# A change to a kernel

A Trainium2 kernel in Tile. Each change is traced through the code before it is run; then its result is given, and at the end why.

## The inputs

The reference program's inputs, by name, type and shape:

~~~text
x: float32 [16, 128, 512]
ctx_512: float32 [16, 128, 128]
L0_ffn_gate_weight: float32 [32, 512]
L0_ffn_e_bias: float32 [32]
L0_ffn_w1: float32 [32, 256, 512]
L0_ffn_w2: float32 [32, 512, 256]
L0_ffn_w3: float32 [32, 256, 512]
L0_ffn_shared_w1: float32 [256, 512]
L0_ffn_shared_w2: float32 [512, 256]
L0_ffn_shared_w3: float32 [256, 512]
~~~

## The kernel

This version passes the check below. Parts that the changes do not touch are left out, as marked.

~~~python
from contextlib import ExitStack, nullcontext
import concourse.bass as bass
import concourse.tile as tile
from concourse import mybir
from concourse.bass import ts
from concourse.masks import make_identity
from concourse._compat import with_exitstack
F32 = mybir.dt.float32
F16 = mybir.dt.float16
I32 = mybir.dt.int32
AF = mybir.ActivationFunctionType
ALU = mybir.AluOpType
AX = mybir.AxisListType
PSUM = bass.MemoryType.PSUM
DRAM = bass.MemoryType.DRAM
P = 128
EPS = 1e-5
HD = 16
G = 4
NG = 8
TOPK_GROUP = 4
SCALING = 2.5
LOWEST = -3.4e38
TOPK = 8
NW = 3
ROOM = [704, 660, 640, 628, 616, 608, 604, 600, 596, 584, 580, 560, 544, 540, 540, 536]
ROOM += [528, 520, 512, 512, 508, 500, 496, 492, 488, 480, 480, 472, 464, 460, 448, 440]
CAPS = (
    [704, 672] + [640] * 3 + [608] * 6 + [576] + [544] * 6 + [512] * 7 + [480] * 5 + [448] * 2
)
ORDER = [18, 0, 11, 1, 29, 2, 3, 4]
ORDER += [r for k in range(6) for r in (5 + k, 12 + k)]
ORDER += [*range(19, 29), 30, 31]
BIG = 32768
WARM = 18
FILL = {-1: 4, 0: 3}
# ... lines 37 to 52 left out
):
    nc = tc.nc
    B, S, D = x.shape
    E, _, ND, I = w1.shape
    NI = I // P
    KV = D // HD // G
    NT = B
    NTB = NT // 4
    TB = 512
    GE = E // NG
    begins = [sum(CAPS[r] for r in ORDER[:k]) for k in range(E + 1)]
    begin_of = {r: begins[k] for k, r in enumerate(ORDER)}
    NS = begins[E] // P
    const = ctx.enter_context(tc.tile_pool(name="const", bufs=1))
    xpool = ctx.enter_context(tc.tile_pool(name="xp", bufs=1))
    xnp = ctx.enter_context(tc.tile_pool(name="xnp", bufs=3))
    dram = ctx.enter_context(tc.tile_pool(name="dram", bufs=1, space=DRAM))
    ident = const.tile([P, P], F32, name="ident")
    xs = [xpool.tile([P, D], F32, tag=f"x{b}", name=f"x{b}") for b in range(B)]
    xnT = [
        xpool.tile([P, ND, TB], F32, tag=f"xnT{k}", name=f"xnT{k}") for k in range(NTB)
    ]
    def layernorm_stats(b, mv):
        st = xnp.tile([P, 6], F32, tag="st", name="st")
        nc.vector.bn_stats(st, xs[b])
        nc.vector.bn_aggr(mv[:, b, :], st)
    def layernorm_rstd(mv, rstd, eng):
        n = mv.shape[1]
        ve = xnp.tile([P, B], F32, tag="ve", name="ve")[:, 0:n]
        eng.tensor_scalar(ve, mv[:, :, 1], EPS, None, ALU.add)
        r = xnp.tile([P, B], I32, tag="r", name="r")[:, 0:n]
        eng.tensor_scalar(
            r, ve.bitcast(I32), -0.5, float(0x5F3759DF), ALU.mult, ALU.add
        )
        r = r.bitcast(F32)
        h = xnp.tile([P, B], F32, tag="h", name="h")[:, 0:n]
        for i in range(3):
            to = rstd if i == 2 else r
            if eng is nc.vector:
                eng.scalar_tensor_tensor(h, r, -0.5, r, ALU.mult, ALU.mult)
                eng.tensor_tensor(h, h, ve, ALU.mult)
                eng.scalar_tensor_tensor(to, h, 1.5, r, ALU.add, ALU.mult)
            else:
                eng.tensor_tensor(h, r, r, ALU.mult)
                eng.tensor_tensor(h, h, ve, ALU.mult)
                eng.tensor_scalar(h, h, -0.5, 1.5, ALU.mult, ALU.add)
                eng.tensor_tensor(to, h, r, ALU.mult)
    def normalized_T(b, mv, rstd, dst, ps_tr):
        xn = xnp.tile([P, D], F32, tag="xn", name="xn")
        nc.vector.tensor_scalar(
            xn, xs[b], mv[:, b, 0:1], rstd[:, b : b + 1], ALU.subtract, ALU.mult
        )
        tr = ps_tr.tile([P, ND, P], F32, tag="tr", name="tr")
        for k in range(ND):
            nc.tensor.transpose(tr[:, k, :], xn[:, ts(k, P)], ident)
        nc.scalar.copy(dst, tr)
        return xn
    rc = ctx.enter_context(tc.tile_pool(name="rc", bufs=1))
    fp = ctx.enter_context(tc.tile_pool(name="fp", bufs=2))
    sap = ctx.enter_context(tc.tile_pool(name="sap", bufs=1))
    mv1 = const.tile([P, B, 2], F32, name="mv1")
    rstd1 = const.tile([P, B], F32, name="rstd1")
    mv2 = const.tile([P, B, 2], F32, name="mv2")
    rstd2 = const.tile([P, B], F32, name="rstd2")
    logits = const.tile([P, NT, E], F32, name="logits")
    gw = const.tile([P, ND, E], F32, name="gw")
    eb = const.tile([P, E], F32, name="eb")
    sup = const.tile([P, 2, ND, I], F32, name="sup")
    sdn = const.tile([P, NI, D], F32, name="sdn")
    rows = dram.tile([NT * P, D + E], F32, name="rows")
    not_small = const.tile([1, 1], I32, name="not_small")
    token = const.tile([P, NS], I32, name="token")
    owner = const.tile([P, E], F32, name="owner")
    owner2 = const.tile([P, E - 1], F32, name="owner2")
    order = const.tile([1, E], I32, name="order")
    limit = const.tile([P, E], F32, name="limit")
    more = const.tile([1, 1], I32, name="more")
    def first_rstd(first, n, eng=nc.vector):
        bs = slice(first, first + n)
        layernorm_rstd(mv1[:, bs, :], rstd1[:, bs], eng)
    def iota(shape, pattern, mult, dtype, name, base=0):
        i = ints.tile(shape, I32, tag="i", name="i")
        nc.gpsimd.iota(i, pattern, base=base, channel_multiplier=mult)
        f = rc.tile(shape, dtype, name=name)
        nc.gpsimd.tensor_copy(f, i)
        return f
    def fixed(shape, dtype, name, value):
        t = rc.tile(shape, dtype, name=name)
        nc.gpsimd.memset(t, value)
        return t
    SYNC = mybir.DependencyInfo(mybir.DependencyClass.Sync, mybir.DependencyReason.DATA)
    ORDERED = {
# ... lines 145 to 151 left out
    table = const.tile([P, 1], F32, name="table")
    nc.vector.memset(table, 0.0)
    wz = const.tile([P, P], F32, name="wz")
    nc.vector.memset(wz, 0.0)
    make_identity(nc, ident)
    ints = ctx.enter_context(tc.tile_pool(name="ints", bufs=2))
# ... lines 158 to 165 left out
    before = fixed([P, P], F16, "before", 0.0)
# ... lines 167 to 175 left out
    def second_rstd(first, n, eng=nc.vector):
        bs = slice(first, first + n)
        layernorm_rstd(mv2[:, bs, :], rstd2[:, bs], eng)
    xn2 = {}
    def gate_rows(b, eng):
        xn = xnp.tile([P, D], F32, tag="xn", name="xn")
        eng.tensor_scalar(
            xn, xs[b], mv2[:, b, 0:1], rstd2[:, b : b + 1], ALU.subtract, ALU.mult
        )
        nc.sync.dma_start(rows[ts(b, P), 0:D], xn)
        xn2[b] = xn
    def gate_turn(b, tr, copy=nc.scalar.copy):
        xn = xn2.pop(b)
        for k in range(ND):
            nc.tensor.transpose(tr[:, k, :], xn[:, ts(k, P)], ident)
        copy(xnT[b // 4][:, :, ts(b % 4, P)], tr)
    def gate_logits(b, ps_lg):
        cols = ts(b % 4, P)
        lg = ps_lg.tile([P, 2 * P], F32, tag="lg", name="lg")[:, 0:E]
        for k in range(ND):
            nc.tensor.matmul(
                lg,
                lhsT=xnT[b // 4][:, k, cols],
                rhs=gw[:, k, :],
                start=(k == 0),
                stop=(k == ND - 1),
            )
        nc.vector.tensor_copy(logits[:, b, :], lg)
    acts = [sap.tile([P, NI, TB], F32, name=f"sa{k}") for k in range(NTB)]
    def shared_up(k, i, bank, later, products):
        g, u = bank(), bank()
        sl = fp.tile([P, TB], F32, tag="ssl", name="ssl")
        for w, acc in ((0, g), (1, u)):
            for d in range(ND):
# ... lines 210 to 216 left out
                if d == ND - 1 and w == 0:
                    later.append(lambda: nc.scalar.activation(sl, g, AF.Silu))
                if d == ND - 1 and w == 1:
                    products.append(
# ... lines 221 to 223 left out
    HP = 2 * HD
    NJ = KV // 2
    quarter = [slice(4 * k, 4 * k + 4) for k in range(NTB)]
    def attention_small():
        with ExitStack() as ph:
            kpool = ph.enter_context(tc.tile_pool(name="kp", bufs=1))
            ap2 = ph.enter_context(tc.tile_pool(name="ap2", bufs=2))
            pp = ph.enter_context(tc.tile_pool(name="pp", bufs=5))
            ps_sc = ph.enter_context(tc.tile_pool(name="ps_sc", bufs=2, space=PSUM))
            ps_x = ph.enter_context(tc.tile_pool(name="ps_x", bufs=1, space=PSUM))
            ps_lg = ph.enter_context(tc.tile_pool(name="ps_lg", bufs=1, space=PSUM))
            ps_oT = ph.enter_context(tc.tile_pool(name="ps_oT", bufs=1, space=PSUM))
            qTs, ps, oTs, xqs = {}, {}, {}, {}
            cn = kpool.tile([P, B, KV * HD], F32, name="cn")
            cTs = kpool.tile([P, B, P], F32, name="cTs")
            def load_keys(k, eng):
                eng.dma_start(
                    cTs[:, quarter[k], :], cT[quarter[k]].rearrange("b e t -> e b t")
                )
            def load_values(k, eng):
                eng.dma_start(
                    cn[:, quarter[k], :], c[quarter[k]].rearrange("b t e -> t b e")
                )
            for half, eng in enumerate((nc.sync, nc.scalar)):
                rows_of_half = slice(half * P // 2, (half + 1) * P // 2)
                eng.dma_start(xs[0][rows_of_half], x[0][rows_of_half])
            nc.sync.dma_start(xs[1], x[1])
            load_keys(0, nc.sync)
            for b in range(2, 4):
                nc.sync.dma_start(xs[b], x[b])
            load_values(0, nc.sync)
            for k in range(1, NTB):
                load_keys(k, nc.sync)
                load_values(k, nc.sync)
                for b in range(4 * k, 4 * k + 4):
                    nc.sync.dma_start(xs[b], x[b])
                if k == 1:
                    nc.sync.dma_start(gw, gwT)
# ... lines 262 to 265 left out
            warm = ps_lg.tile([P, 2 * P], F32, tag="lg", name="warm")[:, 0:P]
            def keep_warm(n):
                for _ in range(n):
                    nc.tensor.matmul(warm, lhsT=wz, rhs=wz, start=True, stop=True)
            keep_warm(WARM)
            nc.scalar.activation(table, table, AF.Exp)
            odd = kpool.tile([P, 2], F32, name="odd")
            for i in range(2):
                nc.vector.tensor_reduce(
                    odd[:, i : i + 1],
                    ident.rearrange("p (j i d) -> p i j d", i=2, d=HD)[:, i],
                    AX.XY,
                    ALU.add,
                )
            kzs = [kpool.tile([P, 4, 2, P], F32, name=f"kz{k}") for k in range(2)]
            vas = [kpool.tile([P, 4, KV, HP], F32, name=f"va{k}") for k in range(2)]
            def keys(k):
                for i in range(2):
                    to, of = kzs[k % 2][:, :, i, :], cTs[:, quarter[k], :]
                    if k == 0:
                        nc.scalar.activation(to, of, AF.Copy, scale=odd[:, i : i + 1])
                    else:
                        nc.gpsimd.tensor_scalar(to, of, odd[:, i : i + 1], None, ALU.mult)
            def fixed_values(k, eng):
                eng.memset(vas[k], 0.0)
                eng.memset(vas[k][:, :, :, HD : HD + 1], 1.0)
            def values_of(k):
                (nc.gpsimd.tensor_copy if k else nc.scalar.copy)(
                    vas[k % 2][:, :, :, 0:HD].rearrange("p b k d -> p (b k) d"),
                    cn[:, quarter[k], :].rearrange("p b (k d) -> p (b k) d", d=HD),
                )
            kn = kpool.tile([P, NTB, 4 * KV], F32, name="kn")
            def key_lengths(k):
                sq = kpool.tile([P, 4 * KV, HD], F32, tag="sq", name="sq")
                nc.scalar.activation(
                    sq.rearrange("p k d -> p (k d)"),
                    cn[:, quarter[k], :].rearrange("p b e -> p (b e)"),
                    AF.Square,
                )
                nc.vector.tensor_reduce(kn[:, k, :], sq, AX.X, ALU.add)
            km = kpool.tile([P, 1], F32, name="km")
            kTs = []
            def longest():
                nc.vector.tensor_reduce(km, kn, AX.XY, ALU.max)
            def longest_turned():
                kTs.append(ps_lg.tile([P, 2 * P], F32, tag="lg", name="kT")[0:1, 0:P])
                nc.tensor.transpose(kTs[0], km, ident)
            def compare_lengths():
                kmax = kpool.tile([1, 1], F32, name="kmax")
                nc.vector.tensor_reduce(kmax, kTs[0], AX.X, ALU.max)
                nc.vector.tensor_scalar(
                    not_small, kmax, 75.0**2 * HD / D, None, ALU.is_ge
                )
            def rows_of(b):
                xqs[b] = ap2.tile([P, G, KV, HD], F32, tag="xq", name="xq")
                nc.vector.tensor_scalar(
                    xqs[b].rearrange("p g k d -> p k g d"),
                    xs[b].rearrange("p (k g d) -> p k g d", g=G, d=HD),
                    mv1[:, b, 0:1],
                    rstd1[:, b : b + 1],
                    ALU.subtract,
                    ALU.mult,
                )
            fixed_values(0, nc.vector)
            layernorm_stats(0, mv1)
            first_rstd(0, 1)
            rows_of(0)
            layernorm_stats(1, mv1)
            keys(0)
            values_of(0)
            H = P // 2
            halves = [slice(h * H, (h + 1) * H) for h in range(2)]
            def transposes(*sets):
                x = ps_x.tile([P, 2, 2, 2, P], F32, tag="x", name="x")
                for s, (of, split, _) in enumerate(sets):
                    for k in range(4):
                        for h, rows in enumerate(halves):
                            if split:
                                to = x[:, h, :, s, ts(k, P // 4)]
                                by = ident[rows, rows].rearrange("p (a b) -> p a b", a=2)
                            else:
                                to = x[:, h, k // 2, s, ts(k % 2, H)]
                                by = ident[rows, rows]
                            nc.tensor.matmul(
                                to,
                                lhsT=of[rows, k, :],
                                rhs=by,
                                start=True,
                                stop=True,
                                is_transpose=True,
                                tile_position=(h * H, 0),
                            )
                for s, (_, _, then) in enumerate(sets):
                    then(x[:, :, :, s])
            def queries(b):
                xn = xqs.pop(b).rearrange("p g k d -> p g (k d)")
                def then(x):
                    qTs[b] = ap2.tile([P, 2, 2, P], F32, tag="qT", name="qT")
                    nc.vector.tensor_copy(qTs[b], x)
                return xn, False, then
            def scores(b, i):
                scs = [ps_sc.tile([P, 2, TB], F32, tag="sc", name="sc") for _ in range(NJ // 2)]
                qT = qTs[b].rearrange("p h r s -> p (h r s)")
                for j in range(NJ):
                    rows = slice(j * HP, (j + 1) * HP)
                    nc.tensor.matmul(
                        scs[j // 2][:, j % 2],
                        lhsT=kzs[b // 4 % 2][rows, b % 4, i, :],
                        rhs=qT[rows],
                        start=True,
                        stop=True,
                        tile_position=(j * HP, 0),
                    )
                for j, sc in enumerate(scs):
                    p = pp.tile([P, 2, TB], F32, tag="p", name="p")
                    nc.scalar.activation(p, sc, AF.Exp, scale=1.0 / HD**0.5)
                    ps[b, i, 2 * j], ps[b, i, 2 * j + 1] = p[:, 0], p[:, 1]
            def values(b, i):
                oT = ps_oT.tile([P, TB], F32, tag="oT", name="oT")
# ... lines 385 to 393 left out
                t = ap2.tile([P, G, P], F32, tag="oTs", name="oTs")
# ... lines 395 to 399 left out
            def add(b, i, o):
                ri = ap2.tile([P, NJ, G], F32, tag="ri", name="ri")
                nc.vector.reciprocal(ri, o[:, :, :, HD])
                at = ap2.tile([P, NJ, G, HD], F32, tag="at", name="at")
                nc.vector.tensor_tensor(
                    at,
                    o[:, :, :, 0:HD],
                    ri.unsqueeze(3).to_broadcast([P, NJ, G, HD]),
                    ALU.mult,
                )
                part = xs[b].rearrange("p (j i g d) -> p i j g d", i=2, g=G, d=HD)[:, i]
                nc.gpsimd.tensor_tensor(part, part, at, ALU.add)
            def added(b, i):
                return (
                    oTs.pop((b, i)),
                    True,
                    lambda x: add(b, i, x.rearrange("p h r (g e) -> p (h r) g e", e=HP)),
                )
            def turn_of(b):
                def then(x):
                    nc.scalar.copy(
                        xnT[b // 4][:, :, ts(b % 4, P)].rearrange(
                            "p (r k) (h s) -> p h r k s", r=2, h=2
                        ),
                        x.rearrange("p h r (k s) -> p h r k s", k=2),
                    )
                return xn2.pop(b).rearrange("p (k d) -> p k d", d=P), False, then
            parts_of = {}
            fold = kpool.tile([P, E], F32, name="fold")
            def fold_of():
                nc.vector.tensor_reduce(
                    fold, ident.rearrange("p (k e) -> p e k", e=E), AX.X, ALU.add
                )
            def gate_parts(b):
                lgT = ps_lg.tile([P, 2 * P], F32, tag="lg", name="lgT")
                for k in range(ND):
                    nc.tensor.matmul(
                        lgT[k * E : (k + 1) * E],
                        lhsT=gw[:, k, :],
                        rhs=xnT[b // 4][:, k, ts(b % 4 // 2, 2 * P)],
                        start=True,
                        stop=True,
                        tile_position=(0, k * E),
                    )
                parts_of[b] = ap2.tile([P, 2 * P], F32, tag="lgTs", name="lgTs")
                nc.scalar.copy(parts_of[b], lgT)
            def gate_sums(b):
                t = parts_of.pop(b)
                lg = ps_lg.tile([P, 2 * P], F32, tag="lg", name="lg2")[:, 0 : 2 * E]
                for i in range(2):
                    nc.tensor.matmul(
                        lg[:, ts(i, E)], lhsT=t[:, ts(i, P)], rhs=fold, start=True, stop=True
                    )
                nc.vector.tensor_copy(
                    logits[:, b : b + 2, :], lg.rearrange("p (b e) -> p b e", e=E)
                )
            items = [(b, i) for b in range(B) for i in range(2)]
            N = len(items)
            head, tail = {}, {}
            def at_head(n, f, *a):
                head.setdefault(n, []).append((f, a))
            def at_tail(n, f, *a):
                tail.setdefault(n, []).append((f, a))
            for b in (2, 3):
                at_head(0, layernorm_stats, b, mv1)
            at_tail(0, first_rstd, 1, 3)
            at_tail(0, rows_of, 1)
            at_tail(1, rows_of, 2)
            for b, n in ((4, 1), (5, 1), (6, 2), (7, 2)):
                at_tail(n, layernorm_stats, b, mv1)
            at_head(3, first_rstd, 4, 4, nc.gpsimd)
            for k in range(2, NTB):
                for m in range(4):
                    at_head(8 * k - 10 + m // 2, layernorm_stats, 4 * k + m, mv1)
                at_head(8 * k - 8, first_rstd, 4 * k, 4, nc.gpsimd)
            for b in range(3, B):
                at_head(2 * b - 3, rows_of, b)
            at_head(3, fixed_values, 1, nc.gpsimd)
            at_head(4, keys, 1)
            at_head(5, values_of, 1)
            for k in range(2, NTB):
                at_head(8 * k - 7, keys, k)
                at_head(8 * k - 6, values_of, k)
            for k in range(NTB):
                at_head(17 + k, key_lengths, k)
            at_head(21, longest)
            at_tail(21, longest_turned)
            at_tail(22, compare_lengths)
            turned, parts, sums = {}, {}, {}
            at_head(4, fold_of)
            for first in range(0, 12, 3):
                for b in range(first, first + 3):
                    at_tail(2 * b + 4, layernorm_stats, b, mv2)
                at_head(2 * first + 9, second_rstd, first, 3, nc.gpsimd)
            for b in range(11):
                n = min(2 * b + 13, b + 21)
                turned[n] = b
                at_head(max(n - 3, b + 19 if b > 8 else 0), gate_rows, b, nc.gpsimd)
            at_head(30, gate_rows, 11, nc.gpsimd)
# ... lines 499 to 501 left out
            at_tail(28, layernorm_stats, 12, mv2)
            at_head(30, layernorm_stats, 13, mv2)
            at_head(30, second_rstd, 12, 2, nc.gpsimd)
            at_tail(31, gate_rows, 12, nc.vector)
            transposes(queries(0))
            keep_warm(FILL[-1])
            for n in range(N):
                for f, a in head.get(n, ()):
                    f(*a)
                scores(*items[n])
                if n == 1:
                    transposes(queries(1))
                if n > 0:
                    values(*items[n - 1])
                if n in parts:
                    gate_parts(parts[n])
                sets = []
                if n % 2 == 0 and 0 < n // 2 < B - 1:
                    sets.append(queries(n // 2 + 1))
                if n > 1:
                    sets.append(added(*items[n - 2]))
                if n in turned:
                    sets.append(turn_of(turned[n]))
                if sets:
                    transposes(*sets)
                keep_warm(FILL.get(n, 0))
                if n in sums:
# ... lines 529 to 531 left out
            gu = ps_sc.tile([P, 2, TB], F32, tag="sc", name="gu")
# ... lines 533 to 535 left out
            def filler(n):
                for _ in range(n):
                    next(matmuls)
            transposes(added(*items[N - 2]), turn_of(11))
            values(*items[N - 1])
            gate_sums(8)
            gate_rows(13, nc.vector)
            both = ps_x.tile([P, 2, ND, P], F32, tag="x", name="tr")
            tr, o = both[:, 0], both[:, 1]
            gate_turn(12, tr)
            last = oTs.pop(items[N - 1])
            for g in range(G):
                nc.tensor.transpose(o[:, g], last[:, g, :], ident)
            add(*items[N - 1], o.rearrange("p g (j e) -> p j g e", e=HP))
            gate_turn(13, tr)
            layernorm_stats(14, mv2)
# ... lines 552 to 555 left out
            layernorm_stats(15, mv2)
            second_rstd(14, 2)
            filler(1)
            gate_parts(12)
            filler(2)
            gate_rows(15, nc.vector)
            gate_rows(14, nc.vector)
            gate_sums(12)
            gate_turn(15, tr)
            gate_turn(14, o, nc.vector.tensor_copy)
            filler(1)
            gate_parts(14)
# ... lines 568 to 570 left out
    def attention_general():
        for b in range(B):
            nc.sync.dma_start(xs[b], x[b])
        with ExitStack() as ph:
            ps_tr = ph.enter_context(tc.tile_pool(name="ps_tr", bufs=1, space=PSUM))
            kpool = ph.enter_context(tc.tile_pool(name="kp", bufs=1))
            ap2 = ph.enter_context(tc.tile_pool(name="ap2", bufs=2))
            ap3 = ph.enter_context(tc.tile_pool(name="ap3", bufs=3))
            ps_sc = ph.enter_context(tc.tile_pool(name="ps_sc", bufs=3, space=PSUM))
            ps_pT = ph.enter_context(tc.tile_pool(name="ps_pT", bufs=2, space=PSUM))
            ps_o = ph.enter_context(tc.tile_pool(name="ps_o", bufs=2, space=PSUM))
            NKB = 2
            kbds = []
            for i in range(NKB):
                kb = kpool.tile([P, ND, 2 * G, P], F32, tag=f"kbd{i}", name=f"kbd{i}")
                (nc.gpsimd if i else nc.vector).memset(kb, 0.0)
                kbds.append(kb)
            def load_bd(b):
                src = cT[b].rearrange("(n k d) t -> d k n t", n=ND, k=2)
                for j in range(2 * G):
                    nc.sync.dma_start(
                        kbds[b % NKB][j * HD : (j + 1) * HD, :, j, :], src[:, j // G]
                    )
            load_bd(0)
            for b in range(B):
                layernorm_stats(b, mv1)
            first_rstd(0, B)
            qTs, vas, scs, pTs, os = {}, {}, {}, {}, {}
            def prepare(b):
                if b > 0:
                    load_bd(b)
                cv = ap3.tile([P, KV * HD], F32, tag="cv", name="cv")
                nc.sync.dma_start(cv, c[b])
                va = ap3.tile([P, KV, HD + 1], F32, tag="va", name="va")
                nc.gpsimd.memset(va[:, :, HD : HD + 1], 1.0)
                nc.gpsimd.tensor_copy(
                    va[:, :, 0:HD], cv.rearrange("p (k d) -> p k d", d=HD)
                )
                qT = ap2.tile([P, ND, P], F32, tag="qT", name="qT")
                normalized_T(b, mv1, rstd1, qT, ps_tr)
                qTs[b], vas[b] = qT, va
            def scores(b, k):
                sc = ps_sc.tile([P, G, P], F32, tag="sc", name="sc")
                nc.tensor.matmul(
                    sc,
                    lhsT=qTs[b][:, k // 2, :],
                    rhs=kbds[b % NKB][:, k // 2, (k % 2) * G : (k % 2 + 1) * G, :],
                    start=True,
                    stop=True,
                )
                mx = ap3.tile([P, G], F32, tag="mx", name="mx")
                nc.vector.tensor_reduce(mx, sc, AX.X, ALU.max)
                ex = ap3.tile([P, G, P], F32, tag="ex", name="ex")
                nc.vector.tensor_tensor(
                    ex, sc, mx.unsqueeze(2).to_broadcast([P, G, P]), ALU.subtract
                )
                nc.scalar.activation(ex, ex, AF.Exp, scale=1.0 / HD**0.5)
                scs[b, k] = ex
            def transposed(b, k):
                ex = scs.pop((b, k))
                pp = ps_pT.tile([P, G, P], F32, tag="pp", name="pp")
                for g in range(G):
                    nc.tensor.transpose(pp[:, g, :], ex[:, g, :], ident)
                pT = ap3.tile([P, G, P], F32, tag="pT", name="pT")
                nc.scalar.copy(pT, pp)
                pTs[b, k] = pT
            HK = KV // 2
            def values(b, k):
                pT = pTs.pop((b, k))
                if k % HK == 0:
                    os[b] = ps_o.tile([P, HK, G, HD + 1], F32, tag="o", name="o")
# ... lines 642 to 650 left out
                if k % HK == HK - 1:
                    of = o.rearrange("p k g e -> p (k g) e")
                    ri = ap2.tile([P, HK * G], F32, tag="ri", name="ri")
                    nc.vector.reciprocal(ri, of[:, :, HD])
                    at = ap2.tile([P, HK * G, HD], F32, tag="at", name="at")
                    nc.vector.tensor_tensor(
                        at,
                        of[:, :, 0:HD],
                        ri.unsqueeze(2).to_broadcast([P, HK * G, HD]),
                        ALU.mult,
                    )
                    half = xs[b][:, ts(k // HK, HK * G * HD)]
                    nc.gpsimd.tensor_tensor(
                        half, half, at.rearrange("p h d -> p (h d)"), ALU.add
                    )
            items = [(b, k) for b in range(B) for k in range(KV)]
            prepare(0)
            for i in range(len(items) + 3):
                if i < len(items):
                    b, k = items[i]
                    if k == KV // 2 and b + 1 < B:
                        prepare(b + 1)
                    scores(b, k)
                if 0 <= i - 2 < len(items):
                    transposed(*items[i - 2])
                if 0 <= i - 3 < len(items):
                    values(*items[i - 3])
        with ExitStack() as ph:
            ps_lg = ph.enter_context(tc.tile_pool(name="ps_lg", bufs=1, space=PSUM))
            ps_tr = ph.enter_context(tc.tile_pool(name="ps_tr", bufs=1, space=PSUM))
            for b in range(B):
                layernorm_stats(b, mv2)
            second_rstd(0, B)
            for b in range(B):
                gate_rows(b, nc.vector)
                gate_turn(b, ps_tr.tile([P, ND, P], F32, tag="tr", name="tr"))
                gate_logits(b, ps_lg)
    def all_weights(comb):
        with tc.tile_pool(name="rt", bufs=1) as rt:
            def new(shape, name):
                return rt.tile(shape, F32, tag=name, name=name)
# ... lines 692 to 697 left out
            NQ = NT * NG
# ... lines 699 to 701 left out
            nc.vector.tensor_tensor(
                hi.rearrange("p q a -> p (q a)"), pair[:, :, 0], pair[:, :, 1], ALU.max
            )
            nc.vector.tensor_tensor(
                lo.rearrange("p q a -> p (q a)"), pair[:, :, 0], pair[:, :, 1], ALU.min
            )
            top = new([P, NQ], "top")
            nc.vector.tensor_tensor(top, hi[:, :, 0], hi[:, :, 1], ALU.max)
            s1 = new([P, NQ], "s1")
            nc.vector.tensor_tensor(s1, hi[:, :, 0], hi[:, :, 1], ALU.min)
            s2 = new([P, NQ], "s2")
            nc.vector.tensor_tensor(s2, lo[:, :, 0], lo[:, :, 1], ALU.max)
            nc.vector.tensor_tensor(s1, s1, s2, ALU.max)
            gs = new([P, NT, NG], "gs")
            nc.vector.tensor_tensor(gs.rearrange("p t q -> p (t q)"), top, s1, ALU.add)
# ... lines 717 to 755 left out
    def rest():
        with ExitStack() as ctx:
            keep = ctx.enter_context(tc.tile_pool(name="keep", bufs=1))
            wp = ctx.enter_context(tc.tile_pool(name="wp", bufs=2))
            comb = keep.tile([P, NT, E], F32, name="comb")
            nc.sync.dma_start(comb, rows.rearrange("(t p) d -> p t d", p=P)[:, :, D:])
            full = [P, NT, E]
            past = keep.tile(full, F32, name="past")
# ... lines 764 to 770 left out
            with tc.tile_pool(name="ps_tr", bufs=2, space=PSUM) as ps_tr:
                for b in range(B):
                    nc.sync.dma_start(xs[b], out[b])
                    xn2[b] = xnp.tile([P, D], F32, tag="xn", name="xn")
                    nc.sync.dma_start(xn2[b], rows[ts(b, P), 0:D])
                    gate_turn(b, ps_tr.tile([P, ND, P], F32, tag="tr", name="tr"))
            def expert_sum(up, dn, e=None):
                for k in range(NTB):
                    a = wp.tile([P, NI, TB], F32, tag="a", name="a")
                    for i in range(NI):
                        gu = [ps_gu.tile([P, TB], F32, tag="gu", name="gu") for _ in range(2)]
# ... lines 782 to 790 left out
                        sl = wp.tile([P, TB], F32, tag="sl", name="sl")
                        nc.scalar.activation(sl, gu[0], AF.Silu)
                        nc.vector.tensor_tensor(a[:, i, :], sl, gu[1], ALU.mult)
                    for b in range(4 * k, 4 * k + 4):
                        y = ps_y.tile([P, D], F32, tag="y", name="y")
# ... lines 796 to 815 left out
            with tc.If(flag > 0):
                attention_general()
                all_weights(comb)
                with ExitStack() as ph:
                    ps_gu = ph.enter_context(tc.tile_pool(name="ps_gu", bufs=4, space=PSUM))
                    ps_y = ph.enter_context(tc.tile_pool(name="ps_y", bufs=2, space=PSUM))
                    expert_sum(sup, sdn)
            with ExitStack() as ph:
                ps_gu = ph.enter_context(tc.tile_pool(name="ps_gu", bufs=4, space=PSUM))
                ps_y = ph.enter_context(tc.tile_pool(name="ps_y", bufs=2, space=PSUM))
                for e in range(E):
                    up = wp.tile([P, 2, ND, I], F32, tag="up", name="up")
                    dn = wp.tile([P, NI, D], F32, tag="dn", name="dn")
# ... lines 829 to 833 left out
    def slot_tokens(b, sr, sq, tile_q, tok, oh, engine, meanwhile=()):
        n = tile_q.shape[1]
        hr = oh.tile([P, TOPK, P], F16, tag="hr", name="hr")
        hq = oh.tile([P, TOPK, n], F16, tag="hq", name="hq")
# ... lines 838 to 844 left out
        ht = oh.tile([P, TOPK, P], F16, tag="ht", name="ht")
        nc.scalar.activation(ht, hr, AF.Copy, scale=token1[:, b : b + 1])
# ... lines 847 to 860 left out
    def finish_tokens(token, tok, oh):
        empty = oh.tile(list(tok.shape), F32, tag="empty", name="empty")
        nc.vector.tensor_scalar(empty, tok, 0.5, float(2 * NT * P), ALU.is_lt, ALU.mult)
        nc.vector.scalar_tensor_tensor(token, tok, -1.0, empty, ALU.add, ALU.add)
    def experts(ups, in_order, later, products):
# ... lines 866 to 868 left out
        wp = ctx.enter_context(tc.tile_pool(name="wp", bufs=1))
        wup = [wp.tile([P, 2, ND, I], F32, name=f"wup{r}") for r in range(NW)]
        wdn = [wp.tile([P, NI, D], F32, name=f"wdn{r}") for r in range(NW)]
        NG_BUF = 8
        xgs = [wp.tile([P, D + E], F32, name=f"xg{r}") for r in range(NG_BUF)]
        for t in xgs:
            nc.gpsimd.memset(t, 0.0)
        ranked = wp.tile([E, 2, E + 1], F32, name="ranked")
        rank_at = wp.tile([E, E], F32, name="rank_at")
# ... lines 878 to 883 left out
        in_next = wp.tile([P, E - 1], F32, name="in_next")
# ... lines 885 to 888 left out
        outside = wp.tile([P, E - 1], F32, name="outside")
# ... lines 890 to 892 left out
        token2 = wp.tile([P, E - 1], I32, name="token2")
        ps_y = ctx.enter_context(tc.tile_pool(name="ps_y", bufs=1, space=PSUM))
        ps_z = ctx.enter_context(tc.tile_pool(name="ps_z", bufs=1, space=PSUM))
        ps_gu = ctx.enter_context(tc.tile_pool(name="ps_gu", bufs=2, space=PSUM, side="right"))
        ps_rt = early.enter_context(tc.tile_pool(name="ps_rt", bufs=1, space=PSUM))
        ps_sm = early.enter_context(tc.tile_pool(name="ps_sm", bufs=2, space=PSUM))
        oh = early.enter_context(tc.tile_pool(name="oh", bufs=2))
        tok = ps_rt.tile([P, NS], F32, tag="tok", name="tok")
# ... lines 901 to 917 left out
        def bank():
            return ps_gu.tile([P, TB], F32, tag="gu", name="gu")
        def all_ups():
            for k, i in ups:
                yield from shared_up(k, i, bank, later, products)
        matmuls = all_ups()
        def up_matmuls(n):
            for _ in range(n):
                next(matmuls, None)
        def route():
            rt = early.enter_context(tc.tile_pool(name="rt", bufs=1))
            def new(shape, name, dtype=F32, home=None):
                return rt.tile(shape, dtype, tag=home or name, name=name)
# ... lines 931 to 942 left out
            NQ = NT * NG
# ... lines 944 to 1013 left out
            small = ps_sm.tile([P, 512], F32, tag="small", name="count")
# ... lines 1015 to 1044 left out
            rank = ps_rt.tile([P, NT, E], F32, tag="rank", name="rank")
            nc.tensor.matmul(rank, lhsT=before, rhs=sel, start=True, stop=False)
            for b in range(NT - 1):
# ... lines 1048 to 1054 left out
                if b == 3:
                    small2 = ps_sm.tile([P, 512], F32, tag="small", name="places")
# ... lines 1057 to 1120 left out
            def flags():
                over = new([1, E], "over")
                nc.vector.tensor_copy(over, count[0:1])
                nc.vector.tensor_tensor(over, over, cap[0:1], ALU.subtract)
                most = new([1, 1], "most")
                nc.vector.tensor_reduce(most, over, AX.X, ALU.max)
                nc.vector.scalar_tensor_tensor(
                    more, most, float(ROOM[0]), not_small, ALU.is_gt, ALU.max
                )
                nc.vector.tensor_tensor(owner2, owner[:, 1:], owner[:, : E - 1], ALU.subtract)
                nc.vector.tensor_tensor(owner2, owner2, in_next, ALU.mult)
                nc.vector.tensor_tensor(owner2, owner2, owner[:, : E - 1], ALU.add)
            def weights():
                nc.vector.scalar_tensor_tensor(
                    comb,
                    comb,
                    SCALING,
                    sm.unsqueeze(2).to_broadcast([P, NT, E]),
                    ALU.mult,
                    ALU.mult,
                )
                nc.sync.dma_start(rows.rearrange("(t p) d -> p t d", p=P)[:, :, D:], comb)
            return sr, sq, weights, flags
        def shared_down(b):
            y = (ps_y, ps_z)[b % 2].tile([P, D], F32, tag="y", name="y")
            for i in range(NI):
                nc.tensor.matmul(
                    y,
                    lhsT=acts[b // 4][:, i, ts(b % 4, P)],
                    rhs=sdn[:, i, :],
                    start=(i == 0),
                    stop=(i == NI - 1),
                )
            products.append(lambda: add_down(b, y))
        def add_down(b, y):
            nc.vector.tensor_tensor(xs[b], y, xs[b], ALU.add)
            nc.sync.dma_start(out[b], xs[b])
# ... lines 1158 to 1196 left out
        ps_x = ctx.enter_context(tc.tile_pool(name="ps_x", bufs=2, space=PSUM))
        tp = ctx.enter_context(tc.tile_pool(name="tp", bufs=3))
# ... lines 1199 to 1206 left out
        def parts(j):
            for n, (k, first, end) in enumerate(pieces):
                a, b = max(first, j * P), min(end, (j + 1) * P)
                if a < b:
                    yield n, a - j * P, b - j * P, a - first
        xg, yws = {}, {}
        wt = wp.tile([P, NS], F32, name="wt")
        def gather(j):
            t = xgs[j % NG_BUF]
            nc.gpsimd.indirect_dma_start(
                out=t,
                out_offset=None,
                in_=rows[:, :],
                in_offset=bass.IndirectOffsetOnAxis(ap=token[:, j : j + 1], axis=0),
                bounds_check=NT * P - 1,
                oob_is_err=False,
            )
            xg[j] = t
        H = P // 2
        NX = 4
        def turn(js):
            trs = [
                ps_x.tile([P, 2, 2, ND, H], F32, tag="trx", name="trx")
# ... lines 1230 to 1246 left out
        def turned(j, tr, copy):
# ... lines 1248 to 1263 left out
            own = tp.tile([P, E], F32, tag="own", name="own")
# ... lines 1265 to 1272 left out
        def up(n, i, w, banks):
# ... lines 1274 to 1276 left out
            acc = banks[w] = pool.tile([P, TB], F32, tag=("y" if pool is ps_z else "gu"), name="gu")
# ... lines 1278 to 1285 left out
            if w == 0:
                banks[2] = tp.tile([P, TB], F32, tag="sl", name="sl")
# ... lines 1288 to 1292 left out
        def columns(a, b):
            m = next(m for m in (P, P // 2, P // 4) if a % m == b % m == 0)
            while a < b:
                yield a, a + m
                a += m
        sent = {}
        def send(j, k, a, b):
# ... lines 1300 to 1312 left out
            for of in sent.get(k - 1, []):
                tc.add_manual_dep(ins, of.name, SYNC, reason="the place before")
            sent[k].append(ins)
        waiting = []
        def down(j, ps_y=ps_y):
            y = ps_y.tile([P, D], F32, tag="y", name="y")
# ... lines 1319 to 1333 left out
            yws[j] = tp.tile([P, D], F32, tag="yw", name="yw", bufs=4)
# ... lines 1335 to 1349 left out
        def gather_next():
            nonlocal n_gathered
            while n_gathered < min(NS, n_turned + NG_BUF):
                gather(n_gathered)
                n_gathered += 1
        def turn_next(n):
            nonlocal n_turned
            js = range(n_turned, min(n_turned + n, NS))
            gather_next()
            turn(js)
            n_turned += len(js)
        def slices_of(n):
            end = pieces[n][2]
            return -(-end // P), end // P
# ... lines 1364 to 1406 left out
):
# ... lines 1408 to 1410 left out
    def rows_inner(w):
        w = np.asarray(w)
        *lead, rows, k = w.shape
        w = w.reshape(*lead, rows, k // P, P)
        n = len(lead)
        return np.ascontiguousarray(w.transpose(*range(n), n + 2, n + 1, n))
# ... lines 1417 to 1432 left out
    for name, a in ins.items():
        arrays[f"in_{name}_dram"] = a
        args.append(
            nc.dram_tensor(
# ... lines 1437 to 1439 left out
    args.append(
        nc.dram_tensor("out_0_dram", ins["x"].shape, F32, kind="ExternalOutput").ap()
# ... lines 1442 to 1447 left out
~~~

## The check

Each version is built for the chip and then run in the instruction-level simulator with its race detector on. The run must end, and the outputs must be finite and agree with the reference within bounds. A version can fail by a data race, a semaphore race, a deadlock, NaN or inf, wrong values, a read of memory that it has not written, or a refusal by the build. The simulator fills memory that was never written with NaN and refuses most reads of bytes that still belong to an earlier tile. Tile gives a tile its slot at its first write; tiles of one tag take their slots in the order in which the code first writes them, while other ready work may be reordered; a deadlock over slots is found when the kernel is built.

## Change 1, to the kernel above

~~~diff
--- before.py
+++ after.py
@@ -72,14 +72,13 @@
     xnT = [
         xpool.tile([P, ND, TB], F32, tag=f"xnT{k}", name=f"xnT{k}") for k in range(NTB)
     ]
-    def layernorm_stats(b, mv):
+    def layernorm_stats(b, norm):
         st = xnp.tile([P, 6], F32, tag="st", name="st")
         nc.vector.bn_stats(st, xs[b])
-        nc.vector.bn_aggr(mv[:, b, :], st)
-    def layernorm_rstd(mv, rstd, eng):
-        n = mv.shape[1]
+        nc.vector.bn_aggr(mv[:, norm[b], :], st)
+    def layernorm_rstd(first, n, eng=nc.vector):
         ve = xnp.tile([P, B], F32, tag="ve", name="ve")[:, 0:n]
-        eng.tensor_scalar(ve, mv[:, :, 1], EPS, None, ALU.add)
+        eng.tensor_scalar(ve, mv[:, first : first + n, 1], EPS, None, ALU.add)
         r = xnp.tile([P, B], I32, tag="r", name="r")[:, 0:n]
         eng.tensor_scalar(
             r, ve.bitcast(I32), -0.5, float(0x5F3759DF), ALU.mult, ALU.add
@@ -87,7 +86,7 @@
         r = r.bitcast(F32)
         h = xnp.tile([P, B], F32, tag="h", name="h")[:, 0:n]
         for i in range(3):
-            to = rstd if i == 2 else r
+            to = rstd[:, first : first + n] if i == 2 else r
             if eng is nc.vector:
                 eng.scalar_tensor_tensor(h, r, -0.5, r, ALU.mult, ALU.mult)
                 eng.tensor_tensor(h, h, ve, ALU.mult)
@@ -97,11 +96,12 @@
                 eng.tensor_tensor(h, h, ve, ALU.mult)
                 eng.tensor_scalar(h, h, -0.5, 1.5, ALU.mult, ALU.add)
                 eng.tensor_tensor(to, h, r, ALU.mult)
-    def normalized_T(b, mv, rstd, dst, ps_tr):
+    def normalized(out, of, b, norm, eng=nc.vector):
+        n = norm[b]
+        eng.tensor_scalar(out, of, mv[:, n, 0:1], rstd[:, n : n + 1], ALU.subtract, ALU.mult)
+    def normalized_T(b, dst, ps_tr):
         xn = xnp.tile([P, D], F32, tag="xn", name="xn")
-        nc.vector.tensor_scalar(
-            xn, xs[b], mv[:, b, 0:1], rstd[:, b : b + 1], ALU.subtract, ALU.mult
-        )
+        normalized(xn, xs[b], b, FIRST)
         tr = ps_tr.tile([P, ND, P], F32, tag="tr", name="tr")
         for k in range(ND):
             nc.tensor.transpose(tr[:, k, :], xn[:, ts(k, P)], ident)
@@ -110,10 +110,10 @@
     rc = ctx.enter_context(tc.tile_pool(name="rc", bufs=1))
     fp = ctx.enter_context(tc.tile_pool(name="fp", bufs=2))
     sap = ctx.enter_context(tc.tile_pool(name="sap", bufs=1))
-    mv1 = const.tile([P, B, 2], F32, name="mv1")
-    rstd1 = const.tile([P, B], F32, name="rstd1")
-    mv2 = const.tile([P, B, 2], F32, name="mv2")
-    rstd2 = const.tile([P, B], F32, name="rstd2")
+    mv = const.tile([P, 2 * B, 2], F32, name="mv")
+    rstd = const.tile([P, 2 * B], F32, name="rstd")
+    FIRST = [*range(12), *range(15, 19)]
+    SECOND = [*range(12, 15), *range(19, 2 * B)]
     logits = const.tile([P, NT, E], F32, name="logits")
     gw = const.tile([P, ND, E], F32, name="gw")
     eb = const.tile([P, E], F32, name="eb")
@@ -127,9 +127,6 @@
     order = const.tile([1, E], I32, name="order")
     limit = const.tile([P, E], F32, name="limit")
     more = const.tile([1, 1], I32, name="more")
-    def first_rstd(first, n, eng=nc.vector):
-        bs = slice(first, first + n)
-        layernorm_rstd(mv1[:, bs, :], rstd1[:, bs], eng)
     def iota(shape, pattern, mult, dtype, name, base=0):
         i = ints.tile(shape, I32, tag="i", name="i")
         nc.gpsimd.iota(i, pattern, base=base, channel_multiplier=mult)
@@ -173,15 +170,10 @@
     tri = fixed([P, NG, NG], F16, "tri", 0.0)
     for i in range(1, NG):
         nc.gpsimd.memset(tri[:, i, 0:i], 1.0)
-    def second_rstd(first, n, eng=nc.vector):
-        bs = slice(first, first + n)
-        layernorm_rstd(mv2[:, bs, :], rstd2[:, bs], eng)
     xn2 = {}
     def gate_rows(b, eng):
         xn = xnp.tile([P, D], F32, tag="xn", name="xn")
-        eng.tensor_scalar(
-            xn, xs[b], mv2[:, b, 0:1], rstd2[:, b : b + 1], ALU.subtract, ALU.mult
-        )
+        normalized(xn, xs[b], b, SECOND, eng)
         nc.sync.dma_start(rows[ts(b, P), 0:D], xn)
         xn2[b] = xn
     def gate_turn(b, tr, copy=nc.scalar.copy):
@@ -279,13 +271,10 @@
                 )
             kzs = [kpool.tile([P, 4, 2, P], F32, name=f"kz{k}") for k in range(2)]
             vas = [kpool.tile([P, 4, KV, HP], F32, name=f"va{k}") for k in range(2)]
-            def keys(k):
-                for i in range(2):
-                    to, of = kzs[k % 2][:, :, i, :], cTs[:, quarter[k], :]
-                    if k == 0:
-                        nc.scalar.activation(to, of, AF.Copy, scale=odd[:, i : i + 1])
-                    else:
-                        nc.gpsimd.tensor_scalar(to, of, odd[:, i : i + 1], None, ALU.mult)
+            def keys(k, i):
+                nc.scalar.activation(
+                    kzs[k % 2][:, :, i, :], cTs[:, quarter[k], :], AF.Copy, scale=odd[:, i : i + 1]
+                )
             def fixed_values(k, eng):
                 eng.memset(vas[k], 0.0)
                 eng.memset(vas[k][:, :, :, HD : HD + 1], 1.0)
@@ -318,20 +307,19 @@
                 )
             def rows_of(b):
                 xqs[b] = ap2.tile([P, G, KV, HD], F32, tag="xq", name="xq")
-                nc.vector.tensor_scalar(
+                normalized(
                     xqs[b].rearrange("p g k d -> p k g d"),
                     xs[b].rearrange("p (k g d) -> p k g d", g=G, d=HD),
-                    mv1[:, b, 0:1],
-                    rstd1[:, b : b + 1],
-                    ALU.subtract,
-                    ALU.mult,
+                    b,
+                    FIRST,
                 )
             fixed_values(0, nc.vector)
-            layernorm_stats(0, mv1)
-            first_rstd(0, 1)
+            layernorm_stats(0, FIRST)
+            layernorm_rstd(0, 1)
             rows_of(0)
-            layernorm_stats(1, mv1)
-            keys(0)
+            layernorm_stats(1, FIRST)
+            for i in range(2):
+                keys(0, i)
             values_of(0)
             H = P // 2
             halves = [slice(h * H, (h + 1) * H) for h in range(2)]
@@ -361,7 +349,7 @@
                 xn = xqs.pop(b).rearrange("p g k d -> p g (k d)")
                 def then(x):
                     qTs[b] = ap2.tile([P, 2, 2, P], F32, tag="qT", name="qT")
-                    nc.vector.tensor_copy(qTs[b], x)
+                    nc.scalar.copy(qTs[b], x)
                 return xn, False, then
             def scores(b, i):
                 scs = [ps_sc.tile([P, 2, TB], F32, tag="sc", name="sc") for _ in range(NJ // 2)]
@@ -461,47 +449,47 @@
             def at_tail(n, f, *a):
                 tail.setdefault(n, []).append((f, a))
             for b in (2, 3):
-                at_head(0, layernorm_stats, b, mv1)
-            at_tail(0, first_rstd, 1, 3)
+                at_head(0, layernorm_stats, b, FIRST)
+            at_tail(0, layernorm_rstd, 1, 3)
             at_tail(0, rows_of, 1)
             at_tail(1, rows_of, 2)
             for b, n in ((4, 1), (5, 1), (6, 2), (7, 2)):
-                at_tail(n, layernorm_stats, b, mv1)
-            at_head(3, first_rstd, 4, 4, nc.gpsimd)
-            for k in range(2, NTB):
-                for m in range(4):
-                    at_head(8 * k - 10 + m // 2, layernorm_stats, 4 * k + m, mv1)
-                at_head(8 * k - 8, first_rstd, 4 * k, 4, nc.gpsimd)
+                at_tail(n, layernorm_stats, b, FIRST)
+            at_head(3, layernorm_rstd, 4, 4, nc.gpsimd)
+            for b, n in zip(range(8, B), (5, 7, 8, 9, 11, 13, 14, 15)):
+                at_head(n, layernorm_stats, b, FIRST)
             for b in range(3, B):
                 at_head(2 * b - 3, rows_of, b)
             at_head(3, fixed_values, 1, nc.gpsimd)
-            at_head(4, keys, 1)
+            at_head(4, keys, 1, 0)
+            at_head(5, keys, 1, 1)
             at_head(5, values_of, 1)
             for k in range(2, NTB):
-                at_head(8 * k - 7, keys, k)
+                for i in range(2):
+                    at_head(8 * k - 7 + 2 * i, keys, k, i)
                 at_head(8 * k - 6, values_of, k)
             for k in range(NTB):
-                at_head(17 + k, key_lengths, k)
+                at_head(8 + 2 * k, key_lengths, k)
             at_head(21, longest)
             at_tail(21, longest_turned)
             at_tail(22, compare_lengths)
             turned, parts, sums = {}, {}, {}
             at_head(4, fold_of)
-            for first in range(0, 12, 3):
-                for b in range(first, first + 3):
-                    at_tail(2 * b + 4, layernorm_stats, b, mv2)
-                at_head(2 * first + 9, second_rstd, first, 3, nc.gpsimd)
+            for b in range(14):
+                at_tail(2 * b + 4, layernorm_stats, b, SECOND)
+            for n, group in ((9, (8, 7)), (15, (15, 7)), (21, (22, 3)), (27, (25, 3)), (31, (28, 2))):
+                at_head(n, layernorm_rstd, *group, nc.gpsimd)
             for b in range(11):
                 n = min(2 * b + 13, b + 21)
                 turned[n] = b
-                at_head(max(n - 3, b + 19 if b > 8 else 0), gate_rows, b, nc.gpsimd)
-            at_head(30, gate_rows, 11, nc.gpsimd)
+                if b < 9:
+                    at_head(n - 3, gate_rows, b, nc.gpsimd)
+                else:
+                    at_head(n - 1, gate_rows, b, nc.vector)
+            at_head(31, gate_rows, 11, nc.vector)
             for b in range(0, 8, 2):
                 parts[2 * b + 16], sums[2 * b + 17] = b, b
             parts[31] = 8
-            at_tail(28, layernorm_stats, 12, mv2)
-            at_head(30, layernorm_stats, 13, mv2)
-            at_head(30, second_rstd, 12, 2, nc.gpsimd)
             at_tail(31, gate_rows, 12, nc.vector)
             transposes(queries(0))
             keep_warm(FILL[-1])
@@ -516,10 +504,10 @@
                 if n in parts:
                     gate_parts(parts[n])
                 sets = []
+                if n > 1:
+                    sets.append(added(*items[n - 2]))
                 if n % 2 == 0 and 0 < n // 2 < B - 1:
                     sets.append(queries(n // 2 + 1))
-                if n > 1:
-                    sets.append(added(*items[n - 2]))
                 if n in turned:
                     sets.append(turn_of(turned[n]))
                 if sets:
@@ -542,19 +530,19 @@
             gate_rows(13, nc.vector)
             both = ps_x.tile([P, 2, ND, P], F32, tag="x", name="tr")
             tr, o = both[:, 0], both[:, 1]
-            gate_turn(12, tr)
             last = oTs.pop(items[N - 1])
             for g in range(G):
                 nc.tensor.transpose(o[:, g], last[:, g, :], ident)
             add(*items[N - 1], o.rearrange("p g (j e) -> p j g e", e=HP))
+            gate_turn(12, tr)
             gate_turn(13, tr)
-            layernorm_stats(14, mv2)
+            layernorm_stats(14, SECOND)
             gate_parts(10)
             filler(1)
             gate_sums(10)
             nc.scalar.activation(table, table, AF.Sigmoid)
-            layernorm_stats(15, mv2)
-            second_rstd(14, 2)
+            layernorm_stats(15, SECOND)
+            layernorm_rstd(SECOND[14], 2)
             filler(1)
             gate_parts(12)
             filler(2)
@@ -593,8 +581,9 @@
                     )
             load_bd(0)
             for b in range(B):
-                layernorm_stats(b, mv1)
-            first_rstd(0, B)
+                layernorm_stats(b, FIRST)
+            for first, n in ((0, 12), (15, 4)):
+                layernorm_rstd(first, n)
             qTs, vas, scs, pTs, os = {}, {}, {}, {}, {}
             def prepare(b):
                 if b > 0:
@@ -607,7 +596,7 @@
                     va[:, :, 0:HD], cv.rearrange("p (k d) -> p k d", d=HD)
                 )
                 qT = ap2.tile([P, ND, P], F32, tag="qT", name="qT")
-                normalized_T(b, mv1, rstd1, qT, ps_tr)
+                normalized_T(b, qT, ps_tr)
                 qTs[b], vas[b] = qT, va
             def scores(b, k):
                 sc = ps_sc.tile([P, G, P], F32, tag="sc", name="sc")
@@ -679,8 +668,9 @@
             ps_lg = ph.enter_context(tc.tile_pool(name="ps_lg", bufs=1, space=PSUM))
             ps_tr = ph.enter_context(tc.tile_pool(name="ps_tr", bufs=1, space=PSUM))
             for b in range(B):
-                layernorm_stats(b, mv2)
-            second_rstd(0, B)
+                layernorm_stats(b, SECOND)
+            for first, n in ((12, 3), (19, 13)):
+                layernorm_rstd(first, n)
             for b in range(B):
                 gate_rows(b, nc.vector)
                 gate_turn(b, ps_tr.tile([P, ND, P], F32, tag="tr", name="tr"))
~~~

### Trace

1. The diff, hunk by hunk.
- `layernorm_stats` and `normalized` now index the shared tiles `mv` [P, 2B, 2] and `rstd` [P, 2B] through `FIRST` and `SECOND`, and `layernorm_rstd` takes a range of their columns.
- `first_rstd` and `second_rstd` are removed, and `gate_rows` uses `SECOND`.
- `keys(k, i)` runs on ScalarE for every k and writes `kzs[k % 2][:, :, i, :]`.
- `rows_of` uses `FIRST`.
- The `qT` copy out of PSUM tag `x` moves to ScalarE.
- The schedule changes for stats, rstd groups, `keys`, `key_lengths` and `gate_rows` (tags `sq`, `xn`, `st`, `ve`, `r`, `h`).
- `added` now precedes `queries` in `sets`.
- `gate_turn(12, tr)` moves after the last `add`.
- `attention_general` computes rstd in column groups.

2. Index maps. `SECOND[14]` followed by 2 columns, and group (19, 13) ending at 2B, give B = 16 and N = 32. `FIRST`: b 0..11 map to columns 0..11, and b 12..15 to 15..18. `SECOND`: b 0..2 map to 12..14, and b ≥ 3 to b+16. The two lists are disjoint and cover 0..31. The largest n is 13, within the `[P, B]` scratch.

3. Is each rstd group's `mv` written before the group reads it? First stats for b 8..15 are at heads 5, 7, 8, 9, 11, 13, 14, 15. Second stats for b are at tail 2b+4. The loop that runs `tail` is left out; tail n is taken as the end of step n, as its name says.
- Group (8, 7) at head 9 reads columns 8..14. First b 8..11 come at heads 5, 7, 8, 9, and b 11 was appended to head 9 before the group. Second b 0..2 come at tails 4, 6, 8.
- (15, 7) at head 15 reads 15..21. First b 12..15 come at heads 11, 13, 14, 15, again appended earlier. Second b 3..5 come at tails 10, 12, 14.
- (22, 3) at head 21: b 6..8, tails 16, 18, 20.
- (25, 3) at head 27: b 9..11, tails 22, 24, 26.
- (28, 2) at head 31: b 12, 13, tails 28, 30.
- After the loop, `layernorm_rstd(SECOND[14], 2)` covers 30, 31, after both stats.
Columns 0, 1..3 and 4..7 keep their old timing. No group reads an unwritten column.

4. Is `rstd` written before its readers? `rows_of(b)` is at head 2b−3.
- b 3 at head 3 uses column 3, written at tail 0.
- b 4 at head 5 uses group (4, 4) from head 3.
- b 8 at head 13 uses the group from head 9.
- b 11 at head 19 uses the same group.
- b 12 at head 21 uses column 15 from head 15.
For `gate_rows`, n = min(2b+13, b+21).
- b 0..2 run at heads 10, 12, 14 and need head 9.
- b 3..5 run at heads 16, 18, 20 and need head 15.
- b 6..8 (n = 25, 27, 29) run at heads 22, 24, 26 and need head 21.
- b 9 (n = 30) runs at head 29 and b 10 (n = 31) at head 30, both needing head 27.
- b 11 runs at head 31, column 27.
- b 12 runs at tail 31 and b 13 after the loop, both after head 31.
Every read follows its write in trace order.

5. Do the stats see the right `xs[b]`? Item (b, i) is index 2b+i and is added at step 2b+i+2, so `xs[b]` is final at step 2b+3. Second stats at tail 2b+4 come later. For b 13 the adds are at steps 28 and 29, with stats at tail 30. For b 14 the adds are at 30 and 31, with stats after the loop. For b 15, `added(*items[N - 2])` and the last `add` precede `layernorm_stats(15, SECOND)`. First stats must precede the first add at step 2b+2: b 8 at 5 against 18, b 15 at 15 against 32. The values are unchanged.

6. Do the `keys` writes overwrite a `kzs` half still needed?
- k = 1 writes `kzs[1]` at heads 4 and 5; its first read is scores at step 8.
- k = 2 writes `kzs[0]` at heads 9 (i = 0) and 11 (i = 1). Quarter 0 last reads at steps 6 (i = 0) and 7 (i = 1), and quarter 2 first reads at 16.
- k = 3 writes `kzs[1]` at heads 17 and 19. Quarter 1 last reads at step 15, and quarter 3 starts at 24.
The operands are SBUF in, SBUF out, with a `[P, 1]` fp32 scale from `odd`. The Trainium skill, "ScalarE: Activation LUTs", allows a per-partition pointer scale and lists copy in every table set. Neither overwrite comes early.

7. `key_lengths(k)` at heads 8, 10, 12, 14 reads `cn[:, quarter[k], :]`. All `load_values` DMAs are traced before the loop, so Tile makes the reader wait for them. `sq` has one slot: ScalarE writes it, VectorE reduces it, and the reduce depends only on that write. `longest` at head 21 sees all four quarters of `kn`.

8. Can tag `xn` (3 slots) deadlock? Tile b is freed by its DMA and by `turn_of(b)` at step n.
- b 0..8: written at n−3 with n stepping by 2, so at most two are live.
- Head 29: b 8 (turned in step 29) and b 9 are live.
- Head 30: b 9 and b 10.
- Head 31: b 10 and b 11.
- Tail 31: b 11 and b 12.
- After the loop, `turn_of(11)` precedes `gate_rows(13)`, leaving 12 and 13.
- Both are turned before `gate_rows(15)` and `gate_rows(14)`.
No write needs a release that is traced after it. Tags `ve`, `r` and `h` are used one call at a time, and `xq` keeps its timing.

9. The order of `sets`. The tile `x` has room for s = 0, 1. `queries` joins on even n up to 28. `turned` has odd n 13..29, then 30 and 31. At n = 30, `n // 2 < B - 1` fails (15 < 15), so the sets are `added` and `turn_of`. The count never reaches three. Each set's `then` receives `x[:, :, :, s]` for its own s, so the swap moves writer and reader together. Matmuls from the two row halves still land at different h, that is 2·2·128 fp32 = 2 KiB apart, in separate banks.

10. PSUM readers of `x`. On even steps VectorE now reads s = 0 in `add` while ScalarE copies s = 1 into `qT`; both slices share the bank of each h. The Trainium skill, "PSUM — Partial Sum Buffer", warns that two reading engines on one bank and quadrant collide, even on disjoint columns. Both reads are of one tile, and Tile serializes same-bank accesses by two engines within a tensor. ScalarE may read PSUM and write fp32 to SBUF. The resulting wait points backwards in trace order: the copy waits on `add`'s VectorE reads, which wait on the transposes and on `ri` and `at` slots freed by earlier adds. There is no cycle.

11. After the loop, `tr` and `o` are `both[:, 0]` and `both[:, 1]`, each 4·128 fp32, one bank apiece. The transposes into `o` now come first, then `gate_turn(12, tr)` and `gate_turn(13, tr)`. The second overwrites `tr` after the first's copy, a dependency within one tile. `xnT` columns for 12 and 13 are written before `gate_parts(12)`. `gate_parts(10)` needs b 10 (step 31) and b 11 (first call after the loop).

12. `attention_general`: groups (0, 12) and (15, 4) cover `FIRST`, and (12, 3) and (19, 13) cover `SECOND`, each after all stats. Space: `mv` is 256 bytes and `rstd` 128 per partition, the same total as the four tiles they replace. Lines of `values` and `shared_up` are left out and untouched by the diff.

13. No fault was found on the printed lines. The riskiest new access is group (15, 7) reading column 18 at head 15, closed by `at_head(n, layernorm_stats, b, FIRST)` being appended before the group. Next is the ScalarE `qT` copy beside VectorE's reads, closed by both reading the single tile `x`. The forecast is that this version passes.

Verdict before the run: it passes the check (chance of passing: 85 in 100).

### Result

The version passed the check. It also gave the right result on a Trainium2 chip.

## Why change 1 passed

A near version read memory that it had not written, or went out of bounds:

~~~text
RuntimeError: Attempt to read data for sbuf tensor mv_96 (id: 27) accessed memory that's partially uninitialized
~~~

From that version to this one:

~~~diff
--- before.py
+++ after.py
@@ -457,6 +457,6 @@
                 at_tail(n, layernorm_stats, b, FIRST)
             at_head(3, layernorm_rstd, 4, 4, nc.gpsimd)
-            for b in range(8, B):
-                at_head(2 * b - 11 if b < 12 else 2 * b - 13, layernorm_stats, b, FIRST)
+            for b, n in zip(range(8, B), (5, 7, 8, 9, 11, 13, 14, 15)):
+                at_head(n, layernorm_stats, b, FIRST)
             for b in range(3, B):
                 at_head(2 * b - 3, rows_of, b)
~~~

The tightest place is the pair of merged `layernorm_rstd` groups that read first-norm columns of `mv`. Group `(8, 7)` at head 9 reads columns 8..14, and `(15, 7)` at head 15 reads 15..21. The rule comes from the code: `at_head` appends and `for f, a in head.get(n, ())` runs in that order, so each `layernorm_stats` must be traced at an earlier step, or earlier in the same head.

The line `zip(range(8, B), (5, 7, 8, 9, 11, 13, 14, 15))` ensures this. It puts b 11 (column 11) at head 9 and b 15 (column 18) at head 15, both appended before the groups, with no step to spare.

The near version's `2 * b - 11 if b < 12 else 2 * b - 13` gives heads 5, 7, 9, 11 and 11, 13, 15, 17. Column 11 is then written at head 11, after the read at head 9, and column 18 at head 17, after the read at head 15. Tile orders a read only after writes traced before it, so the group reads unwritten bytes, which fits "partially uninitialized" on `mv_96`. The message names no instruction; the first hit is likely `eng.tensor_scalar(ve, mv[:, first : first + n, 1], ...)` at head 9.

The trace in hindsight. Step 3 decided it: it matched every changed rstd group against the steps of its stats and noted that b 11 and b 15 are appended before their groups. Step 13 named only column 18 at head 15; column 11 at head 9 is equally tight and is met first in the near version. Step 3 rested on the left-out loop over `tail`, and step 2 inferred B = 16 from indices, not from a printed shape; the pass agrees with both. The run on the chip gave the right result with the ScalarE `qT` copy of step 10 in place.

To carry over. When per-item statistics are merged into one tile and read in column groups on a step schedule, list for each group the step at which every column is written. Where writer and reader share a step, check the order in which they were appended.
